# Last batch: retention key–value products split into half-head pieces on Pool, and the early expert plan on the Vector engine cut into finer pieces spread over the head-pair steps

A Trainium2 kernel in raw Bass, reviewed for correctness before it was run.

## The reference

~~~python
import numpy as np
import jax
import jax.numpy as jnp
def _softmax(x, axis=-1):
    return jax.nn.softmax(x, axis=axis)
def _gelu(x):
    return jax.nn.gelu(x, approximate=True)
def _silu(x):
    return jax.nn.silu(x)
def _sigmoid(x):
    return jax.nn.sigmoid(x)
def _layernorm(x, axis=-1, eps=1e-05):
    m = jnp.mean(x, axis=axis, keepdims=True)
    v = jnp.var(x, axis=axis, keepdims=True)
    return (x - m) / jnp.sqrt(v + eps)
def _scatter_add(tgt, idx, src, axis=0):
    return tgt.at[idx].add(src)
def _segment_sum(src, seg, n):
    return jax.ops.segment_sum(src, seg, n)
kernel_name = 'mk_decoder_preln_d1_seqx_r8_5bb291'
def setup_inputs(seed: int=0):
    np.random.seed(seed)
    _w = jnp.asarray
    def _rec_inputs():
        import jax
        import jax.numpy as jnp
        _rk = jax.random.key(seed)
        x = -0.0002928 + 1 * jax.random.normal(jax.random.fold_in(_rk, 1), (8, 256, 128), jnp.float32)
        _lenS = 256 - jax.random.randint(jax.random.fold_in(_rk, 7), (8,), 0, max(1, 256 // 4) + 1, jnp.int32)
        _lenS2 = 256 - jax.random.randint(jax.random.fold_in(_rk, 8), (8,), 0, max(1, 256 // 4) + 1, jnp.int32)
        _ctx_1024P = jax.random.normal(jax.random.fold_in(_rk, 11), (8, 16, 128), jnp.float32)
        _ctx_1024c = jax.random.dirichlet(jax.random.fold_in(_rk, 511), 0.3 * jnp.ones((16,), jnp.float32), (8, 256))
        _ctx_1024t = jnp.einsum('bsk,bkd->bsd', _ctx_1024c, _ctx_1024P)
        _ctx_1024t = _ctx_1024t * jax.lax.rsqrt(jnp.mean(jnp.square(_ctx_1024t)) + 1e-12) * 0.953939
        ctx_1024 = -1.39393e-06 + 0.999914 * (_ctx_1024t + 0.3 * jax.random.normal(jax.random.fold_in(_rk, 611), (8, 256, 128), jnp.float32))
        return (x, ctx_1024)
    x, ctx_1024 = _rec_inputs()
    def _L0_attn_setup():
        import jax, jax.numpy as jnp
        import numpy as np
        DIM = 128
        HEADS = 16
        DIM_HEAD = 64
        DIM_INNER = HEADS * DIM_HEAD
        SCALE = DIM_HEAD ** (-0.5)
        def rmsnorm(x, w):
            eps = jnp.asarray(jnp.finfo(x.dtype).eps, x.dtype)
            var = jnp.mean(jnp.square(x), axis=-1, keepdims=True)
            return x * jax.lax.rsqrt(var + eps) * w
        key = jax.random.key(seed)
        ks = jax.random.split(key, 6)
        tokens = jax.random.normal(ks[0], (2, 256, DIM), dtype=jnp.float32)
        norm_w = jnp.ones((DIM,), dtype=jnp.float32)
        Wq = jax.random.normal(ks[1], (DIM, DIM_INNER), dtype=jnp.float32) * 0.02
        Wkv = jax.random.normal(ks[2], (DIM, 2 * DIM_INNER), dtype=jnp.float32) * 0.02
        Wout = jax.random.normal(ks[3], (DIM_INNER, DIM), dtype=jnp.float32) * 0.02
        Wg = jax.random.normal(ks[4], (DIM, HEADS), dtype=jnp.float32) * 0.02
        return {'tokens': tokens, 'norm_w': norm_w, 'Wq': Wq, 'Wkv': Wkv, 'Wout': Wout, 'Wg': Wg}
    _L0_attn_all = _L0_attn_setup()
    _L0_attn_in = {k: v for k, v in _L0_attn_all.items() if k in ('norm_w', 'Wq', 'Wkv', 'Wout', 'Wg')}
    del _L0_attn_all
    def _L0_xattn_setup():
        import jax, jax.numpy as jnp
        import numpy as np
        import math
        HIDDEN = 128
        HEADS = 16
        HEAD = HIDDEN // HEADS
        SCALE_BASE = 512.0
        def _gammas(heads):
            return 1.0 - jnp.exp(jnp.linspace(math.log(1.0 / 32.0), math.log(1.0 / 512.0), heads))
        def _xpos(x, downscale):
            S, d = (x.shape[2], x.shape[3])
            half = d // 2
            base_scale = (jnp.arange(0, d, 2, dtype=jnp.float32) + 0.4 * d) / (1.4 * d)
            pos = jnp.arange(S, dtype=jnp.float32)
            scale = base_scale[None, :] ** (pos / SCALE_BASE)[:, None]
            if downscale:
                scale = 1.0 / scale
            inv_freq = 1.0 / 10000.0 ** (jnp.arange(half, dtype=jnp.float32) / half)
            sinusoid = pos[:, None] * inv_freq[None, :]
            sin = jnp.repeat(jnp.sin(sinusoid) * scale, 2, axis=-1)
            cos = jnp.repeat(jnp.cos(sinusoid) * scale, 2, axis=-1)
            x1 = x[..., ::2]
            x2 = x[..., 1::2]
            rot = jnp.stack([-x2, x1], axis=-1).reshape(x.shape)
            return x * cos + rot * sin
        def _decay_mask(S, gammas):
            n = jnp.arange(S)[:, None]
            m = jnp.arange(S)[None, :]
            diff = (n - m).astype(jnp.float32)
            mask = n >= m
            pw = jnp.maximum(diff, 0.0)[None, :, :]
            return jnp.where(mask[None, :, :], gammas[:, None, None] ** pw, 0.0)
        def retention_forward(Q, K, V):
            B, S, _ = Q.shape
            def split(x, hd):
                return x.reshape(B, S, HEADS, hd).transpose(0, 2, 1, 3)
            q = _xpos(split(Q, HEAD), downscale=False)
            k = _xpos(split(K, HEAD), downscale=True)
            v = split(V, HEAD)
            D = _decay_mask(S, _gammas(HEADS).astype(Q.dtype))
            scores = jnp.einsum('bhsd,bhtd->bhst', q, k) * D[None]
            out = jnp.einsum('bhst,bhtd->bhsd', scores, v)
            return out.transpose(0, 2, 1, 3).reshape(B, S, HEADS * HEAD)
        key = jax.random.key(seed)
        kq, kk, kv = jax.random.split(key, 3)
        B, S = (2, 256)
        return {'Q': jax.random.normal(kq, (B, S, HIDDEN), dtype=jnp.float32), 'K': jax.random.normal(kk, (B, S, HIDDEN), dtype=jnp.float32), 'V': jax.random.normal(kv, (B, S, HIDDEN), dtype=jnp.float32)}
    _L0_xattn_all = _L0_xattn_setup()
    _L0_xattn_in = {k: v for k, v in _L0_xattn_all.items() if k in ()}
    del _L0_xattn_all
    def _L0_ffn_setup():
        import jax, jax.numpy as jnp
        import numpy as np
        D = 128
        H = 512
        E = 12
        K = 3
        B, S = (1, 256)
        key = jax.random.key(seed)
        ks = jax.random.split(key, 6)
        scale = 0.02
        x = jax.random.normal(ks[0], (B, S, D), dtype=jnp.float32)
        Wg = jax.random.normal(ks[1], (D, E), dtype=jnp.float32) * scale
        Wup = jax.random.normal(ks[2], (E, D, H), dtype=jnp.float32) * scale
        bup = jax.random.normal(ks[3], (E, H), dtype=jnp.float32) * scale
        Wdown = jax.random.normal(ks[4], (E, H, D), dtype=jnp.float32) * scale
        bdown = jax.random.normal(ks[5], (E, D), dtype=jnp.float32) * scale
        return {'x': x, 'Wg': Wg, 'Wup': Wup, 'bup': bup, 'Wdown': Wdown, 'bdown': bdown}
    _L0_ffn_all = _L0_ffn_setup()
    _L0_ffn_in = {k: v for k, v in _L0_ffn_all.items() if k in ('Wg', 'Wup', 'bup', 'Wdown', 'bdown')}
    del _L0_ffn_all
    return {'x': x, 'ctx_1024': ctx_1024, 'L0_attn_norm_w': _L0_attn_in['norm_w'], 'L0_attn_Wq': _L0_attn_in['Wq'], 'L0_attn_Wkv': _L0_attn_in['Wkv'], 'L0_attn_Wout': _L0_attn_in['Wout'], 'L0_attn_Wg': _L0_attn_in['Wg'], 'L0_ffn_Wg': _L0_ffn_in['Wg'], 'L0_ffn_Wup': _L0_ffn_in['Wup'], 'L0_ffn_bup': _L0_ffn_in['bup'], 'L0_ffn_Wdown': _L0_ffn_in['Wdown'], 'L0_ffn_bdown': _L0_ffn_in['bdown']}
def reference(x, ctx_1024, L0_attn_norm_w, L0_attn_Wq, L0_attn_Wkv, L0_attn_Wout, L0_attn_Wg, L0_ffn_Wg, L0_ffn_Wup, L0_ffn_bup, L0_ffn_Wdown, L0_ffn_bdown):
    import jax
    import jax.numpy as jnp
    def _L0_attn_ref(tokens, norm_w, Wq, Wkv, Wout, Wg):
        import jax, jax.numpy as jnp
        import numpy as np
        DIM = 128
        HEADS = 16
        DIM_HEAD = 64
        DIM_INNER = HEADS * DIM_HEAD
        SCALE = DIM_HEAD ** (-0.5)
        def rmsnorm(x, w):
            eps = jnp.asarray(jnp.finfo(x.dtype).eps, x.dtype)
            var = jnp.mean(jnp.square(x), axis=-1, keepdims=True)
            return x * jax.lax.rsqrt(var + eps) * w
        b, n, _ = tokens.shape
        x = rmsnorm(tokens, norm_w)
        q = x @ Wq
        kv = x @ Wkv
        k, v = jnp.split(kv, 2, axis=-1)
        def split_heads(t):
            return t.reshape(b, n, HEADS, DIM_HEAD).transpose(0, 2, 1, 3)
        q, k, v = map(split_heads, (q, k, v))
        sim = jnp.einsum('bhid,bhjd->bhij', q, k) * SCALE
        causal_mask = jnp.triu(jnp.ones((n, n), dtype=bool), k=1)
        sim = jnp.where(causal_mask, jnp.asarray(-jnp.finfo(sim.dtype).max, sim.dtype), sim)
        attn = jax.nn.softmax(sim, axis=-1)
        out = jnp.einsum('bhij,bhjd->bhid', attn, v)
        gates = jax.nn.sigmoid(x @ Wg)
        gates = gates.transpose(0, 2, 1)[..., None]
        out = gates * out
        out = out.transpose(0, 2, 1, 3).reshape(b, n, DIM_INNER)
        return out @ Wout
    def _L0_xattn_ref(Q, K, V):
        import jax, jax.numpy as jnp
        import numpy as np
        import math
        HIDDEN = 128
        HEADS = 16
        HEAD = HIDDEN // HEADS
        SCALE_BASE = 512.0
        def _gammas(heads):
            return 1.0 - jnp.exp(jnp.linspace(math.log(1.0 / 32.0), math.log(1.0 / 512.0), heads))
        def _xpos(x, downscale):
            S, d = (x.shape[2], x.shape[3])
            half = d // 2
            base_scale = (jnp.arange(0, d, 2, dtype=jnp.float32) + 0.4 * d) / (1.4 * d)
            pos = jnp.arange(S, dtype=jnp.float32)
            scale = base_scale[None, :] ** (pos / SCALE_BASE)[:, None]
            if downscale:
                scale = 1.0 / scale
            inv_freq = 1.0 / 10000.0 ** (jnp.arange(half, dtype=jnp.float32) / half)
            sinusoid = pos[:, None] * inv_freq[None, :]
            sin = jnp.repeat(jnp.sin(sinusoid) * scale, 2, axis=-1)
            cos = jnp.repeat(jnp.cos(sinusoid) * scale, 2, axis=-1)
            x1 = x[..., ::2]
            x2 = x[..., 1::2]
            rot = jnp.stack([-x2, x1], axis=-1).reshape(x.shape)
            return x * cos + rot * sin
        def _decay_mask(S, gammas):
            n = jnp.arange(S)[:, None]
            m = jnp.arange(S)[None, :]
            diff = (n - m).astype(jnp.float32)
            mask = n >= m
            pw = jnp.maximum(diff, 0.0)[None, :, :]
            return jnp.where(mask[None, :, :], gammas[:, None, None] ** pw, 0.0)
        def retention_forward(Q, K, V):
            B, S, _ = Q.shape
            def split(x, hd):
                return x.reshape(B, S, HEADS, hd).transpose(0, 2, 1, 3)
            q = _xpos(split(Q, HEAD), downscale=False)
            k = _xpos(split(K, HEAD), downscale=True)
            v = split(V, HEAD)
            D = _decay_mask(S, _gammas(HEADS).astype(Q.dtype))
            scores = jnp.einsum('bhsd,bhtd->bhst', q, k) * D[None]
            out = jnp.einsum('bhst,bhtd->bhsd', scores, v)
            return out.transpose(0, 2, 1, 3).reshape(B, S, HEADS * HEAD)
        return retention_forward(Q, K, V)
    def _L0_ffn_ref(x, Wg, Wup, bup, Wdown, bdown):
        import jax, jax.numpy as jnp
        import numpy as np
        D = 128
        H = 512
        E = 12
        K = 3
        B, S = (1, 256)
        gate_logits = jnp.einsum('bsd,de->bse', x, Wg)
        topw, sel = jax.lax.top_k(gate_logits, K)
        topw = jax.nn.softmax(topw.astype(jnp.float32), axis=-1).astype(x.dtype)
        cw = jnp.einsum('bsk,bske->bse', topw, jax.nn.one_hot(sel, E, dtype=x.dtype))
        h = jax.nn.gelu(jnp.einsum('bsd,edh->ebsh', x, Wup) + bup[:, None, None, :], approximate=False)
        y = jnp.einsum('ebsh,ehd->ebsd', h, Wdown) + bdown[:, None, None, :]
        return jnp.einsum('bse,ebsd->bsd', cw, y)
    x = x + _L0_attn_ref(_layernorm(x, axis=-1), L0_attn_norm_w, L0_attn_Wq, L0_attn_Wkv, L0_attn_Wout, L0_attn_Wg)
    x = x + _L0_xattn_ref(_layernorm(x, axis=-1), ctx_1024, ctx_1024)
    x = x + _L0_ffn_ref(_layernorm(x, axis=-1), L0_ffn_Wg, L0_ffn_Wup, L0_ffn_bup, L0_ffn_Wdown, L0_ffn_bdown)
    return x
_drawn_inputs = setup_inputs
def setup_inputs(seed=0):
    import zlib
    import numpy as np
    out = dict(_drawn_inputs(seed))
    spreads = {'L0_attn_norm_w': (1.0, 0.6)}
    factors = {'L0_attn_Wq': 8.0,
     'L0_attn_Wkv': 8.0,
     'L0_attn_Wout': 8.0,
     'L0_attn_Wg': 8.0,
     'L0_ffn_Wg': 8.0,
     'L0_ffn_Wup': 8.0,
     'L0_ffn_bup': 64.0,
     'L0_ffn_Wdown': 8.0,
     'L0_ffn_bdown': 200.0}
    for name, (base, spread) in spreads.items():
        noise = np.random.default_rng([zlib.crc32(name.encode()), seed]).standard_normal(out[name].shape)
        drawn = base * np.exp(spread * noise) if base else spread * noise
        out[name] = jnp.asarray(drawn.astype(out[name].dtype))
    for name, factor in factors.items():
        out[name] = (out[name] * factor).astype(out[name].dtype)
    return out
~~~

## The kernel before

This version passed the check below.

Parts that the change does not touch are left out, as marked.

~~~python
from contextlib import ExitStack
import numpy as np
import concourse.bass as bass
from concourse import mybir
F32 = mybir.dt.float32
F32R = mybir.dt.float32r
BF16 = mybir.dt.bfloat16
I32 = mybir.dt.int32
ALU = mybir.AluOpType
ACT = mybir.ActivationFunctionType
AX = mybir.AxisListType
P = 128
B, S, D = 8, 256, 128
T = S // P
NT = B * T
H, DH = 16, 64
PAIRS = H // 2
BLOCKS = 3
RH, RD = 16, 8
HALF = RH * RD * RD // 2
E, HID, TOPK = 12, 512, 3
HC = HID // P
N = B * S
SLOTS = 256
HALVES = SLOTS // P
UNITS = (N * TOPK + E * (P - 1)) // P
EARLY = -(-((B - 2) * S * TOPK - E * (SLOTS - 1)) // SLOTS)
SMALL = E - 1
NEXT = -(-((B - 1) * S * TOPK - E * (SLOTS - 1)) // SLOTS)
LATE = -(-(UNITS - HALVES * NEXT - SMALL) // HALVES)
BIG = NEXT + LATE
PLAIN = NEXT
TILES = BIG + SMALL
DEPTH = 6
CAP = N + SLOTS
PAD = 2 * S + SLOTS
ROWS = E * CAP + SLOTS
ROW = D + 2
SKIP = 1 << 20
FOUT = 4
SCALE = DH ** -0.5
NEG = -3.0e38
FOUND = 3.0e38
LN_EPS = 1e-5
RMS_EPS = float(np.finfo(np.float32).eps)
ROOTS = "natural_log_exp_and_others"
GELUS = "gelu_and_others"
INPUT_SHIFT, RESIDUAL_SHIFT = 20, 40
MAX8 = 8
LGW = E + MAX8
def retention_tables():
# ... lines 52 to 59 left out
    sign = np.tile([-1.0, 1.0], half)
# ... lines 61 to 65 left out
    return np.stack(out).reshape(4, T, P, D).transpose(2, 0, 1, 3).astype(np.float32).copy()
def bc(ap, dim, n):
    shape = list(ap.shape)
    return ap.unsqueeze(dim).broadcast_to(shape[:dim] + [n] + shape[dim:])
def decoder(nc, x, ctx, norm_w, wq, wkv, wout, wg, f_wg, f_wup, f_bup, f_wdown, f_bdown, tables, out):
    with ExitStack() as stack:
        def sb(name, shape, dt=F32):
            return stack.enter_context(nc.sbuf_tensor(name, shape, dt))
        def bank(name):
            return stack.enter_context(nc.psum_tensor(name, [P, 512], F32))
        def sem(name):
            return stack.enter_context(nc.semaphore(name))
# ... lines 78 to 203 left out
        with ExitStack() as first:
            def early(name, shape):
                return first.enter_context(nc.sbuf_tensor(name, shape, F32R))
# ... lines 207 to 224 left out
        sc = stack.enter_context(nc.psum_tensor("sc", [P, 3, 512], F32))
# ... lines 226 to 249 left out
        FIRST, OTHERS = slice(0, P), slice(P, H * DH)
        LAST_CHAIN = 3
# ... lines 252 to 282 left out
        xs = nc.dram_tensor("tokens_by_expert", (ROWS, ROW), F32, kind="Internal").ap()
        ys = nc.dram_tensor("results_by_token", (TOPK * N, D), F32, kind="Internal").ap()
# ... lines 285 to 304 left out
        def _(sp):
# ... lines 306 to 310 left out
            sp.dma_start(tab[:, :, :, :], tables).then_inc(ld_tab, 16)
            sp.dma_start(ctx_b[:, :, :], ctx[0].rearrange("(t p) d -> p t d", p=P)).then_inc(ld_ctx, 16)
            sp.dma_start(wout_sb[:, :, :], wout.rearrange("(c p) d -> p c d", p=P)).then_inc(ld_wo, 16)
            sp.dma_start(fwg_sb[:, :], f_wg).then_inc(ld_wo, 16)
# ... lines 315 to 320 left out
            with sp.Fori(0, B - 1) as i:
                sp.wait_ge(p_kv, at((i, 1), T, 0))
                sp.dma_start(ctx_b[:, :, :], ctx_v[bass.ds(i + 1, 1)].rearrange("a p t d -> p (a t) d")).then_inc(ld_ctx, 16)
            def load(n):
                u = n % DEPTH
# ... lines 326 to 340 left out
            with sp.Fori(0, E) as i:
                r = sp.value_load(pad_row[0:1, bass.ds(i, 1)], min_val=0, max_val=E * CAP - PAD)
                sp.dma_start(xs[bass.ds(r, PAD), :].rearrange("(a p) w -> p a w", p=P), padding[:, :, :]).then_inc(padded, 16)
            sp.wait_ge(v_first, 1)
            for n in range(EARLY):
                load(n)
# ... lines 347 to 373 left out
        def _(pool):
# ... lines 375 to 391 left out
            exact = dict(allow_small_or_imprecise_dtypes=True)
            pool.iota(region[:, :], [[CAP, E]], base=0, channel_multiplier=0, **exact).then_inc(tables_ready, 1)
            pool.iota(steps256[:, :], [[SLOTS, N // SLOTS]], base=0, channel_multiplier=0, **exact).then_inc(tables_ready, 1)
            pool.iota(steps128[:, :], [[P, N // P]], base=0, channel_multiplier=0, **exact).then_inc(tables_ready, 1)
            pool.iota(tau[:, :], [[1, LATE]], base=0, channel_multiplier=0, **exact).then_inc(tables_ready, 1)
            pool.iota(result_row[:, :, :], [[P, T], [N, TOPK]], base=0, channel_multiplier=1).then_inc(tables_ready, 1)
            pool.memset(padding[:, :, 0:D], 0.0)
            pool.memset(padding[:, :, D + 1:ROW], 0.0).then_inc(tables_ready, 1)
            pool.iota(padding[:, :, D:D + 1].bitcast(I32), [[0, PAD // P], [0, 1]], base=SKIP, channel_multiplier=0).then_inc(tables_ready, 1)
            pool.affine_select(out=upto[:, :, :], in_=upto[:, :, :], compare_op=ALU.is_ge, fill=0.0, base=0,
                               pattern=[[1, E], [-1, E]], channel_multiplier=0).then_inc(tables_ready, 1)
            pool.wait_ge(tables_ready, 7)
            pool.dma_start(xs[E * CAP:ROWS, :].rearrange("(a p) w -> p a w", p=P), padding[:, 0:SLOTS // P, :]).then_inc(dispatched, 16)
            pool.memset(spare_p[:, :], 0.0).then_inc(p_cell, 1)
            pool.wait_ge(ld_tab, 16)
            pool.wait_ge(v_split, 5)
            LINKS = 3 + 1 + 3
            BASE = 6
            def rotate(b, link0, src, dst, which):
                c, s = tab[:, 2 * which], tab[:, 2 * which + 1]
                def pairs(a):
                    return a.rearrange("p t (n two) -> p t n two", two=2)
                pool.tensor_tensor(kq1[:, :, :], src[:, :, :], c, ALU.mult).then_inc(p_chain, 1)
                for a, o in ((0, 1), (1, 0)):
                    pool.tensor_tensor(pairs(kq2[:, :, :])[:, :, :, a], pairs(src[:, :, :])[:, :, :, o],
                                       pairs(s)[:, :, :, a], ALU.mult).then_inc(p_chain, 1)
                pool.wait_ge(p_chain, at(b, LINKS, BASE + link0 + 3))
                return pool.tensor_tensor(dst[:, :, :], kq1[:, :, :], kq2[:, :, :], ALU.add)
            def keys(b, at_b, link0):
                pool.wait_ge(ld_ctx, at(b, 16, 16))
                rotate(at_b, link0, ctx_b, kt, 1).then_inc(p_chain, 1)
            def outer(b):
                wait(pool, pe_RET, at(b, 4, 0))
                keys(b, b, 0)
                pool.wait_ge(p_chain, at(b, LINKS, BASE + 4))
                for t in range(T):
                    products(t, kv).then_inc(p_kv, 1)
            def products(t, into):
                k = kt[:, t, :].rearrange("p (h d) -> p h d", h=RH)
                v = ctx_b[:, t, :].rearrange("p (h e) -> p h e", h=RH)
                o = into[:, t, :, :].rearrange("p a (h d e) -> p (a h) d e", d=RD, e=RD)
                return pool.tensor_tensor(o, bc(k, 3, RD), bc(v, 2, RD), ALU.mult)
            def retained(b, t):
                for half in range(2):
                    pool.wait_ge(v_ret, at(b, 4, 2 * t + half + 1))
                    n = 2 * (2 * t + half)
                    q4, q2 = sum4[:, :, :], sum2[:, :, :]
                    pr = prod[:, half, :].rearrange("p (n d) -> p n d", d=RD)
                    pool.tensor_tensor(q4, pr[:, :, 0:4], pr[:, :, 4:8], ALU.add).then_inc(p_sum, 1)
                    pool.wait_ge(p_sum, at(b, 8, n + 1))
                    pool.tensor_tensor(q2, q4[:, :, 0:2], q4[:, :, 2:4], ALU.add).then_inc(p_sum, 1)
                    pool.wait_ge(p_sum, at(b, 8, n + 2))
                    pool.tensor_tensor(ret[:, t, half * 64:(half + 1) * 64], q2[:, :, 0], q2[:, :, 1], ALU.add).then_inc(p_ret, 1)
            def queries(b, link0=4):
                if b == B - 2:
                    pool.wait_ge(p_chain, at(b, LINKS, BASE + link0))
                pool.wait_ge(v_xn2, at(b, 1, 1))
                rotate(b, link0, xn2, qt, 0).then_inc(p_q, 1)
            def carry(n):
                return pool.tensor_tensor(spare_p[:, n:n + 1], tri[:, 0:1], tri[:, 0:1], ALU.mult)
            def pack(b):
                pool.wait_ge(v_xn3, at(b, 1, 1))
                wait(pool, dispatched, at(b, 16 * T * TOPK, 16))
                carry(0)
                for t in range(T):
                    ins = pool.tensor_copy(packed[:, t, :, 0:D], bc(xn3[:, t, :], 1, TOPK))
                ins.then_inc(p_pack, 1)
            def send(b, n):
# ... lines 460 to 463 left out
            def begin(b):
# ... lines 465 to 467 left out
                pool.wait_ge(p_pack, at(b, 1, 1))
                carry(1)
            def dispatch(b):
                begin(b)
                for n in range(T * TOPK):
                    send(b, n)
            def keep(b):
                pool.wait_ge(v_x2, at(b, 1, 1))
                carry(2)
                pool.tensor_copy(x_all[:, bass.ds(tile_of(b, 0), T), :], x2b[:, :, :]).then_inc(p_keep, 1)
            def first_half(b, cur):
                begin(b)
                send(b, 0)
                pool.wait_ge(v_norm, at(cur, PAIRS, 1))
                carry(4)
                send(b, 1)
                pool.wait_ge(v_nm, at(cur, PAIRS, 4))
                carry(5)
                send(b, 2)
            def batch(b, older):
                queries(b)
                if older is not None:
                    send(older, 3)
                for t in range(T):
                    retained(b, t)
                    if older is not None:
                        send(older, 4 + t)
                keep(b)
                pack(b)
                outer(after(b))
                first_half(b, after(after(b)))
            outer(0)
            batch(0, None)
            with pool.Fori(0, B - 3) as i:
                batch((i, 1), (i, 0))
            keys(B - 1, B - 2, 4)
            queries(B - 2, 8)
            send(B - 3, 3)
            retained(B - 2, 0)
            send(B - 3, 4)
            retained(B - 2, 1)
            send(B - 3, 5)
            products(0, kv_last).then_inc(p_kv, 1)
            keep(B - 2)
            products(1, kv_last).then_inc(p_kv, 1)
            pack(B - 2)
            def scatter(n):
                u = n % DEPTH
                pool.wait_ge(p_cell, n + 1)
                pool.wait_ge(f_y, n + 1)
                carry(3).then_inc(p_cell, 1)
                for a in range(halves(n)):
                    pool.indirect_dma_start(
                        out=ys, out_offset=bass.IndirectOffsetOnAxis(ap=row_i[:, u, a:a + 1], axis=0),
                        in_=y_sb[:, u, a, :], in_offset=None,
                        bounds_check=TOPK * N - 1, oob_is_err=False).then_inc(scattered[u], 16)
            begin(B - 2)
            for n in range(3):
                send(B - 2, n)
            queries(B - 1)
            send(B - 2, 3)
            retained(B - 1, 0)
            scatter(0)
            send(B - 2, 4)
            keep(B - 1)
            send(B - 2, 5)
# ... lines 534 to 539 left out
        def _(act):
# ... lines 541 to 571 left out
            def probs(b, s):
                act.wait_ge(v_nm, at(b, PAIRS, s + 1))
                w = s % 2
                for h in (1, 0):
# ... lines 576 to 589 left out
            def kv_high(b, t):
                act.wait_ge(p_kv, at(b, T, t + 1))
                act.activation(kv_hi[:, t, :, :], kv[:, t, :, :], ACT.Copy).then_inc(a_kv, 1)
            def step(cur, prev, nxt, s):
                split = cur is not None and prev is not None and s == 2
                if prev is not None and s in (4, 7):
# ... lines 596 to 667 left out
            def up_high(n):
# ... lines 669 to 671 left out
                if n == 0:
                    act.wait_ge(v_first, 1)
                    act.wait_ge(ld_up, 16)
                if n == EARLY:
# ... lines 676 to 717 left out
        def _(pe):
            pe.wait_ge(consts, 1)
            def x_T(b):
# ... lines 721 to 723 left out
                ins.then_inc(pe_XT, 1)
            def split_product(o, lhs, rhs, last):
                for n, (l, m) in enumerate(((0, 0), (0, 1), (1, 0))):
                    ins = pe.matmul(o, lhs[l], rhs[m], start=(n == 0), stop=(last and n == 2), skip_group_check=True)
                return ins
            def qk_of(b, s, nxt):
                if s == 0:
                    pe.wait_ge(v_xlo, at(b, 1, 1))
                if s == 1:
                    pe.wait_ge(a_xT, at(b, 1, 1))
                if nxt is not None and s == 5:
                    pe.wait_ge(a_xN, at(nxt, 1, 1))
                if b == 0 and s < 2:
                    pe.wait_ge(v_split, 2 * (s + 1))
# ... lines 738 to 831 left out
            def state(b, t, half):
# ... lines 833 to 840 left out
                if b == B - 1:
                    if n == 0:
                        pe.wait_ge(p_kv, at(b, T, T))
                    if t:
                        pe.matmul(o[:, :], ones[:, :], kv_last[:, 0, half, :], start=True, stop=False)
                    pe.matmul(o[:, :], tri[:, :], kv_last[:, t, half, :], start=(t == 0), stop=True).then_inc(pe_RET, 1)
                    return
                if half == 0:
# ... lines 849 to 864 left out
            def counts(cur, b):
# ... lines 866 to 873 left out
                pe.matmul(o[2], ones16[:, :], hit16[:, 1, :], start=False, stop=True).then_inc(pe_CNT, 1)
            def step(cur, prev, nxt, older, s):
                if cur is not None:
                    scores(cur, s)
# ... lines 878 to 907 left out
                if older is not None:
                    counts(cur, older)
            def batch(cur, prev, nxt):
                for s in range(1, PAIRS):
                    step(cur, prev, nxt, None, s)
# ... lines 913 to 953 left out
            def down(n):
                if n == 0:
                    pe.wait_ge(v_first, 1)
                    pe.wait_ge(ld_dn, E * 16)
                if n == EARLY:
# ... lines 959 to 1008 left out
        def _(dve):
# ... lines 1010 to 1017 left out
            LEFT, RIGHT = slice(0, DH), slice(DH, P)
# ... lines 1019 to 1040 left out
            def first_scale(k, a, z):
                dve.tensor_scalar(ms[:, a:z], mv[:, a:z, 1], 1.0 + RMS_EPS, LN_EPS * RMS_EPS, ALU.mult, ALU.add).then_inc(v_mean2, 1)
                dve.wait_ge(v_mean2, k + 1)
                dve.wait_ge(a_guess1, k + 1)
# ... lines 1045 to 1049 left out
            CHAIN = 32
            sent = [0]
            def chain(i=None):
                def link(ins, carry=False):
                    sent[0] += 1
                    ins.then_inc(v_chain, 1)
# ... lines 1056 to 1066 left out
            def maxima(b, s):
                dve.wait_ge(pe_S, at(b, PAIRS, s + 1))
                w = s % 2
                dve.tensor_reduce(nmx[:, w, 0, :], sc[:, w:w + 2, S:S + P], AX.X, ALU.max, negate=True)
                dve.tensor_reduce(nmx[:, w, 1, :], sc[:, w:w + 2, 0:S], AX.X, ALU.max, negate=True).then_inc(v_nm, 1)
            def x_low(b):
                dve.wait_ge(a_xN, at(b, 1, 1))
                dve.tensor_tensor(xN_lo[:, :], xN[:, :], xN_hi[:, :], ALU.subtract).then_inc(v_xlo, 1)
            def ratio(b, s, link):
                if s == 0:
# ... lines 1077 to 1081 left out
                dve.tensor_tensor(rg[:, s % 2, :, :].rearrange("p t (h d) -> p t h d", h=2), bc(rr[:, :, :], 3, DH),
                                  bc(gate[:, :, 2 * s:2 * s + 2], 3, DH), ALU.mult).then_inc(v_rg, 1)
            def scale_out(b, s):
                dve.wait_ge(pe_PV, at(b, PAIRS, s + 1))
                dve.tensor_tensor(oT[:, s, :, :], ob[:, 0:S].rearrange("p (t i) -> p t i", t=T),
                                  pT[:, s % 2, :, BLOCKS * P:], ALU.mult).then_inc(v_norm, 1)
            def v_out(b, n, src, t, half):
                dve.wait_ge(pe_V, at(b, 4, n))
# ... lines 1090 to 1113 left out
            def kv_low(b, t):
                dve.wait_ge(a_kv, at(b, T, t + 1))
                dve.tensor_tensor(kv_lo[:, t, :, :], kv[:, t, :, :], kv_hi[:, t, :, :], ALU.subtract).then_inc(v_kv, 1)
            def read_state(b, t, half):
                n = 2 * t + half
# ... lines 1119 to 1124 left out
                dve.tensor_tensor(prod[:, half, :].rearrange("p (h e d) -> p h e d", h=8, e=RD),
                                  state_bank(b, half)[:, :].rearrange("p (h d e) -> p h e d", h=8, d=RD),
                                  bc(q, 2, RD), ALU.mult).then_inc(v_ret, 1)
            def add_state(t, half, link):
                link(dve.tensor_reduce(ret[:, t, half * 64:(half + 1) * 64], prod[:, half, :].rearrange("p (n d) -> p n d", d=RD), AX.X, ALU.add))
# ... lines 1130 to 1140 left out
            def route_a(b, link):
                dve.wait_ge(pe_LG, at(b, 1, 1))
                dve.tensor_tensor(lg[:, :, 0:E], xb[:, 0:T * E].rearrange("p (t e) -> p t e", t=T),
                                  bc(brs3[:, :], 2, E), ALU.mult).then_inc(v_lg, 1)
                dve.wait_ge(consts_v, 3)
                dve.wait_ge(v_lg, at(b, 1, 1))
                for t in range(T):
                    ins = dve.max(top[:, t, :], lg[:, t, :])
                link(ins)
                dve.tensor_tensor(dl[:, :, :], lg[:, :, 0:E], bc(top[:, :, 0], 2, E), ALU.subtract).then_inc(v_dl, 1)
            def choose(link):
                link(dve.tensor_copy(pick[:, :, 0:TOPK], top[:, :, 0:TOPK]), carry=True)
                for t in range(T):
                    ins = dve.match_replace(rep[:, t, :], pick[:, t, :], lg[:, t, :], FOUND)
# ... lines 1155 to 1157 left out
            def route_b(b, link):
                dve.wait_ge(pe_CNT, at(b, 1, 1))
                link(dve.tensor_tensor(place[:, :, :], xb[:, 64:64 + T * E].rearrange("p (t e) -> p t e", t=T),
                                       bc(filled[:, :], 1, T), ALU.add))
                dve.tensor_tensor(slot1[:, :, :], place[:, :, :], hit[:, :, :], ALU.mult)
                dve.tensor_tensor(filled[:, :], filled[:, :], xb[:, 64 + T * E:64 + 3 * E], ALU.add).then_inc(v_filled, 1)
                dve.wait_ge(a_el, at(b, 1, 1))
                link(dve.tensor_tensor(hw[:, :, :], hit[:, :, :], el[:, :, :], ALU.mult))
                link(dve.tensor_reduce(es[:, :], hw[:, :, :], AX.X, ALU.add))
                link(dve.reciprocal(er[:, :], es[:, :]))
                dve.tensor_tensor(cwb[:, :, :], hw[:, :, :], bc(er[:, :], 2, E), ALU.mult)
            def route_c(b, link):
                dve.wait_ge(v_filled, at(b, 1, 2))
                dve.memset(spare[:, :], 0.0)
                for t in range(T):
                    ins = dve.max(last3[:, t, :], slot1[:, t, :])
                wait(dve, dispatched, at(b, 16 * T * TOPK, 16))
                link(ins)
                dve.tensor_scalar(slot_i[:, :, :], last3[:, :, 0:TOPK], -1.0, None, ALU.add)
                link(dve.tensor_tensor(same[:, :, :, :], bc(slot1[:, :, :], 2, TOPK), bc(last3[:, :, 0:TOPK], 3, E), ALU.is_equal))
                dve.tensor_copy(packed[:, :, :, D].bitcast(I32), result_row[:, :, :])
                link(dve.tensor_tensor(samew[:, :, :, :], same[:, :, :, :], bc(cwb[:, :, :], 2, TOPK), ALU.mult))
                dve.tensor_reduce(packed[:, :, :, D + 1], samew[:, :, :, :], AX.X, ALU.add).then_inc(v_slot, 1)
                link(dve.tensor_scalar(result_row[:, :, :], result_row[:, :, :], float(S), None, ALU.add))
            def step(cur, prev, nxt, older, s, link):
                if (w := lagged(cur, prev, s, 1)) and (s != 2 if cur is not None else s < 1):
                    ratio(*w, link)
                if cur is not None:
                    maxima(cur, s)
                    if s == 4 and nxt is not None:
                        x_low(nxt)
                if older is not None and s == 0:
                    choose(link)
                if cur is None and s == 0:
                    tokens(0)
                if older is not None and s == 1 and cur is not None:
                    route_b(older, link)
                if prev is not None:
                    if s == 2 and cur is not None:
                        for t in range(T):
                            kv_low(prev, t)
                    if s == 3:
                        first_residual(prev, link)
                    if s in (4, 5):
                        read_state(prev, s - 4, 0)
                    if s == 6:
                        second_residual(prev, link)
                    if s == 7:
                        deviation(prev, 1, link)
                        route_a(prev, link)
                if (cur is not None or prev is not None) and (w := lagged(cur, prev, s, 2)) and (cur is not None or s < 2):
                    scale_out(*w)
                if older is not None and s == 1 and cur is None:
                    route_b(older, link)
                if cur is not None and s == 1:
                    v_out(cur, 1, zb, 1, 1)
                    v_out(cur, 3, tb[0], 0, 1)
                if prev is not None:
                    if s in (4, 5):
                        read_state(prev, s - 4, 1)
                    if s == 4:
                        deviation(prev, 0, link)
                if older is not None and s == 0:
                    scale_third()
                if cur is not None and s == 1:
                    ratio(cur, 1, link)
                if older is not None and s == 1:
                    route_c(older, link)
            def batch(cur, prev, nxt, link):
                for s in range(2, PAIRS):
                    step(cur, prev, nxt, None, s, link)
                    if s == 2 and nxt is not None:
                        norm_in(nxt)
                for s in range(2):
                    step(nxt, cur, None, prev, s, link)
            def low_q(c):
                dve.scalar_tensor_tensor(wqk_lo[:, 0, c], wq_sb[:, c], SCALE, wqk_hi[:, 0, c], ALU.mult, ALU.subtract).then_inc(v_split, 1)
            def low_k(c):
                dve.tensor_tensor(wqk_lo[:, 1, c], wkv_sb[:, c], wqk_hi[:, 1, c], ALU.subtract).then_inc(v_split, 1)
            norm_in(0)
            dve.wait_ge(tables_ready, 8)
            dve.tensor_copy(filled[:, :], region[:, :]).then_inc(v_filled, 1)
            dve.wait_ge(a_wqk, 1)
            low_q(FIRST)
# ... lines 1242 to 1249 left out
            dve.wait_ge(a_hi_wv, 1)
            dve.tensor_tensor(wv_lo[:, :], wkv_sb[:, H * DH:], wv_hi[:, :], ALU.subtract).then_inc(v_split, 1)
            dve.wait_ge(ld_xs, 16)
            n1[0] += 1
# ... lines 1254 to 1264 left out
            M = N // SLOTS
            def tile_ends(link, todo):
                link(dve.tensor_tensor(uptot[:, :, :], upto[:, :, :], bc(todo, 1, E), ALU.mult))
                link(dve.tensor_reduce(ends[:, :], uptot[:, :, :], AX.X, ALU.add))
            def first_rows(link, total, size):
                link(dve.tensor_tensor(begun[:, :], total, ends[:, :], ALU.subtract))
                link(dve.scalar_tensor_tensor(base[:, 0:E], begun[:, :], float(size), region[:, :], ALU.mult, ALU.add))
                link(dve.tensor_tensor(jump[:, :], base[:, 1:E + 1], base[:, 0:E], ALU.subtract))
            def experts_past(link, n):
                link(dve.tensor_tensor(past[:, 0:n, :], bc(ends[:, :], 1, n), bc(tau[:, 0:n], 2, E), ALU.is_le))
                link(dve.tensor_tensor(moved[:, 0:n, :], past[:, 0:n, :], bc(jump[:, :], 1, n), ALU.mult))
            def tile_rows(link, n, table, size):
                dve.tensor_reduce(eid[:, 0:n], past[:, 0:n, :], AX.X, ALU.add)
                link(dve.tensor_reduce(rows[:, 0:n], moved[:, 0:n, :], AX.X, ALU.add))
                dve.tensor_scalar(table[:, 1, :], eid[:, 0:n], float(E - 1), None, ALU.min)
                link(dve.scalar_tensor_tensor(rows[:, 0:n], tau[:, 0:n], float(size), rows[:, 0:n], ALU.mult, ALU.add))
                return dve.tensor_scalar(table[:, 0, :], rows[:, 0:n], base[:, 0:1], float(E * CAP), ALU.add, ALU.min)
            def early_plan(part, link):
                if part == 0:
                    link(dve.scalar_tensor_tensor(count[:, :], filled[:, :], float(1 - SLOTS), region[:, :], ALU.add, ALU.subtract))
                    link(dve.tensor_tensor(more[:, :, :], bc(count[:, :], 2, M), bc(steps256[:, :], 1, E), ALU.is_gt))
                    link(dve.tensor_reduce(whole[:, :], more[:, :, :], AX.X, ALU.add))
                if part == 1:
                    tile_ends(link, whole[:, :])
                    link(dve.tensor_tensor(ahead[:, :], ends[:, :], whole[:, :], ALU.subtract))
                    link(dve.tensor_scalar(ahead[:, :], ahead[:, :], -1.0, float(EARLY), ALU.mult, ALU.add))
                    link(dve.scalar_tensor_tensor(used[:, :], ahead[:, :], 0.0, whole[:, :], ALU.max, ALU.min))
                if part == 2:
                    first_rows(link, whole[:, :], SLOTS)
                    experts_past(link, EARLY)
                    tile_rows(link, EARLY, first_plan, SLOTS).then_inc(v_first, 1)
            def later_plan(part, link):
                if part == 0:
                    link(dve.scalar_tensor_tensor(count[:, :], filled[:, :], float(1 - SLOTS), region[:, :], ALU.add, ALU.subtract))
                    link(dve.tensor_tensor(more[:, :, :], bc(count[:, :], 2, M), bc(steps256[:, :], 1, E), ALU.is_gt))
                    link(dve.tensor_reduce(whole[:, :], more[:, :, :], AX.X, ALU.add))
                    link(dve.tensor_tensor(tiles_of[:, :], whole[:, :], used[:, :], ALU.subtract))
                if part == 1:
                    tile_ends(link, tiles_of[:, :])
                    first_rows(link, whole[:, :], SLOTS)
                if part == 2:
                    experts_past(link, NEXT - EARLY)
                    tile_rows(link, NEXT - EARLY, next_plan, SLOTS).then_inc(v_next, 1)
                if part == 3:
                    take(link, NEXT - EARLY)
            def take(link, tiles):
                link(dve.tensor_tensor(ahead[:, :], tiles_of[:, :], ends[:, :], ALU.subtract))
                link(dve.tensor_scalar(ahead[:, :], ahead[:, :], float(tiles), 0.0, ALU.add, ALU.max))
                link(dve.tensor_tensor(ahead[:, :], ahead[:, :], tiles_of[:, :], ALU.min))
                link(dve.tensor_tensor(used[:, :], used[:, :], ahead[:, :], ALU.add))
            def late_plan(part, link):
                if part == 0:
                    link(dve.scalar_tensor_tensor(count[:, :], filled[:, :], float(-P), region[:, :], ALU.add, ALU.subtract))
                    link(dve.tensor_tensor(more[:, :, :], bc(count[:, :], 2, M), bc(steps256[:, :], 1, E), ALU.is_gt))
                    link(dve.tensor_reduce(whole[:, :], more[:, :, :], AX.X, ALU.add))
                    link(dve.tensor_tensor(tiles_of[:, :], whole[:, :], used[:, :], ALU.subtract))
                if part == 1:
                    tile_ends(link, tiles_of[:, :])
                    first_rows(link, whole[:, :], SLOTS)
                if part == 2:
                    experts_past(link, LATE)
                    tile_rows(link, LATE, plan, SLOTS).then_inc(v_plan, 1)
            def late_small_plan(part, link):
                if part == 0:
                    link(dve.tensor_tensor(count[:, :], filled[:, :], region[:, :], ALU.subtract))
                    link(dve.tensor_tensor(more128[:, :, :], bc(count[:, :], 2, N // P), bc(steps128[:, :], 1, E), ALU.is_gt))
                    link(dve.tensor_reduce(units[:, :], more128[:, :, :], AX.X, ALU.add))
                if part == 1:
                    take(link, LATE)
                    link(dve.scalar_tensor_tensor(tiles_of[:, :], used[:, :], float(-HALVES), units[:, :], ALU.mult, ALU.add))
                if part == 2:
                    tile_ends(link, tiles_of[:, :])
                if part == 3:
# ... lines 1338 to 1354 left out
            def tokens(n):
                u = n % DEPTH
                table, k = place_of(n)
                if not plain(n):
                    dve.wait_ge(f_hi, n + 1)
                    dve.tensor_tensor(xgT_lo[:, n % 2, :], ffn_T[:, 0:SLOTS], xgT_hi[:, n % 2, :], ALU.subtract)
                if n == 0:
                    dve.wait_ge(v_first, 1)
                if n == EARLY:
                    dve.wait_ge(v_next, 1)
                if n == NEXT:
# ... lines 1366 to 1372 left out
                elif n >= PLAIN:
                    dve.wait_ge(f_w, n + 1)
                    dve.tensor_tensor(wup_lo[:, n % 2, :], wup_all[:, bass.ds(expert[n], 1), :].rearrange("p a n -> p (a n)"), wup_hi[:, n % 2, :], ALU.subtract).then_inc(f_xg, 1)
                if n >= DEPTH:
                    dve.wait_ge(scattered[u], results_before(n))
                a = slice(0, halves(n))
                if plain(n):
                    dve.wait_ge(ld_e[u], (n // DEPTH + 1) * 16)
                dve.tensor_copy(row_i[:, u, a], xg[:, u, a, D].bitcast(I32))
                dve.tensor_copy(weight[:, u, a], xg[:, u, a, D + 1]).then_inc(f_row, 1)
            def results(n):
                u = n % DEPTH
                if n == 0:
                    dve.wait_ge(ld_bd, 16)
                dve.wait_ge(f_dn, n + 1)
                h = halves(n)
                link(dve.tensor_tensor(y_sb[:, u, 0:h, :], ffn_out(n)[:, 0:h * D].rearrange("p (a d) -> p a d", a=h),
                                  bdn_sb[:, bass.ds(expert[n], 1), :].broadcast_to([P, h, D]), ALU.add))
                for a in range(h):
                    ins = dve.tensor_scalar(y_sb[:, u, a, :], y_sb[:, u, a, :], weight[:, u, a:a + 1], None, ALU.mult)
                ins.then_inc(f_y, 1)
            b = B - 1
            link = chain()
            for s in range(2, PAIRS):
                if s == 2:
                    dve.wait_ge(v_filled, B - 1)
                    dve.tensor_copy(pad_row[:, :], filled[:, :]).then_inc(v_pad, 1)
                step(b, b - 1, None, None, s, link)
                if s in (2, 3, 5):
                    early_plan((2, 3, 5).index(s), link)
            for s in range(2):
                step(None, b, None, b - 1, s, link)
            later_plan(0, link)
            first_residual(b, link)
            tokens(1)
            deviation(b, 0, link)
            read_state(b, 0, 0)
            read_state(b, 0, 1)
            tokens(2)
            results(0)
            later_plan(1, link)
            for half in range(2):
                read_state(b, 1, half)
                dve.wait_ge(v_ret, at(b, 4, half + 3))
                add_state(1, half, link)
                if half == 0:
                    later_plan(2, link)
            second_residual(b, link)
            tokens(3)
            deviation(b, 1, link)
            route_a(b, link)
            choose(link)
            scale_third()
            results(1)
# ... lines 1427 to 1432 left out
            for n in range(LAST_CHAIN + 1, TILES):
                fresh = n + 1 in (EARLY, NEXT)
                if fresh:
                    results(n - 1)
                if n + 1 < TILES:
                    tokens(n + 1)
                if n in (LAST_CHAIN + 1, LAST_CHAIN + 2):
                    late_plan(n - LAST_CHAIN, link)
                if EARLY <= n < EARLY + 7:
                    late_small_plan(n - EARLY, link)
                if not fresh:
                    results(n - 1)
# ... lines 1445 to 1459 left out
_INS = ['x', 'ctx_1024', 'L0_attn_norm_w', 'L0_attn_Wq', 'L0_attn_Wkv', 'L0_attn_Wout', 'L0_attn_Wg', 'L0_ffn_Wg',
        'L0_ffn_Wup', 'L0_ffn_bup', 'L0_ffn_Wdown', 'L0_ffn_bdown']
def kernel(**inputs):
# ... lines 1463 to 1469 left out
    for name, a in arrays.items():
        args.append(nc.dram_tensor(name, a.shape, mybir.dt.from_np(a.dtype), kind="ExternalInput").ap())
    args.append(nc.dram_tensor("out_0", (B, S, D), F32, kind="ExternalOutput").ap())
# ... lines 1473 to 1476 left out
~~~

## The change

During the last attention batch, the Pool engine's large outer products for `kv_last` are cut into four half-head pieces. Each is released by a `v_nm` count, so that it runs in a chosen step and fits between the retention sums of the previous batch. The Vector engine's early routing plan is cut into seven parts, of which parts 1 to 5 fill gaps inside steps 4 to 6. The bookkeeping for `used` moves after the attention steps, because only the later plan reads it, and it now reuses `begun` instead of subtracting again.

~~~diff
--- before.py
+++ after.py
@@ -430,8 +430,16 @@
                 k = kt[:, t, :].rearrange("p (h d) -> p h d", h=RH)
                 v = ctx_b[:, t, :].rearrange("p (h e) -> p h e", h=RH)
                 o = into[:, t, :, :].rearrange("p a (h d e) -> p (a h) d e", d=RD, e=RD)
                 return pool.tensor_tensor(o, bc(k, 3, RD), bc(v, 2, RD), ALU.mult)
+            def last_products(s, t, half):
+                pool.wait_ge(v_nm, at(B - 1, PAIRS, s + 1))
+                carry(6)
+                heads = slice(half * (RH // 2) * RD, (half + 1) * (RH // 2) * RD)
+                k = kt[:, t, heads].rearrange("p (h d) -> p h d", h=RH // 2)
+                v = ctx_b[:, t, heads].rearrange("p (h e) -> p h e", h=RH // 2)
+                o = kv_last[:, t, half, :].rearrange("p (h d e) -> p h d e", d=RD, e=RD)
+                return pool.tensor_tensor(o, bc(k, 3, RD), bc(v, 2, RD), ALU.mult)
             def retained(b, t):
                 for half in range(2):
                     pool.wait_ge(v_ret, at(b, 4, 2 * t + half + 1))
                     n = 2 * (2 * t + half)
@@ -502,15 +510,17 @@
                 batch((i, 1), (i, 0))
             keys(B - 1, B - 2, 4)
             queries(B - 2, 8)
             send(B - 3, 3)
+            last_products(4, 0, 0)
             retained(B - 2, 0)
             send(B - 3, 4)
+            last_products(5, 0, 1).then_inc(p_kv, 1)
             retained(B - 2, 1)
             send(B - 3, 5)
-            products(0, kv_last).then_inc(p_kv, 1)
+            last_products(6, 1, 0)
             keep(B - 2)
-            products(1, kv_last).then_inc(p_kv, 1)
+            last_products(7, 1, 1).then_inc(p_kv, 1)
             pack(B - 2)
             def scatter(n):
                 u = n % DEPTH
                 pool.wait_ge(p_cell, n + 1)
@@ -1179,8 +1189,9 @@
                 link(dve.tensor_tensor(samew[:, :, :, :], same[:, :, :, :], bc(cwb[:, :, :], 2, TOPK), ALU.mult))
                 dve.tensor_reduce(packed[:, :, :, D + 1], samew[:, :, :, :], AX.X, ALU.add).then_inc(v_slot, 1)
                 link(dve.tensor_scalar(result_row[:, :, :], result_row[:, :, :], float(S), None, ALU.add))
             def step(cur, prev, nxt, older, s, link):
+                last = cur is not None and prev is not None and nxt is None
                 if (w := lagged(cur, prev, s, 1)) and (s != 2 if cur is not None else s < 1):
                     ratio(*w, link)
                 if cur is not None:
                     maxima(cur, s)
@@ -1199,15 +1210,21 @@
                     if s == 3:
                         first_residual(prev, link)
                     if s in (4, 5):
                         read_state(prev, s - 4, 0)
+                        if last:
+                            early_plan(2 * s - 7, link)
                     if s == 6:
                         second_residual(prev, link)
+                        if last:
+                            early_plan(5, link)
                     if s == 7:
                         deviation(prev, 1, link)
                         route_a(prev, link)
                 if (cur is not None or prev is not None) and (w := lagged(cur, prev, s, 2)) and (cur is not None or s < 2):
                     scale_out(*w)
+                if last and s in (4, 5):
+                    early_plan(2 * s - 6, link)
                 if older is not None and s == 1 and cur is None:
                     route_b(older, link)
                 if cur is not None and s == 1:
                     v_out(cur, 1, zb, 1, 1)
@@ -1285,15 +1302,21 @@
                     link(dve.tensor_tensor(more[:, :, :], bc(count[:, :], 2, M), bc(steps256[:, :], 1, E), ALU.is_gt))
                     link(dve.tensor_reduce(whole[:, :], more[:, :, :], AX.X, ALU.add))
                 if part == 1:
                     tile_ends(link, whole[:, :])
-                    link(dve.tensor_tensor(ahead[:, :], ends[:, :], whole[:, :], ALU.subtract))
-                    link(dve.tensor_scalar(ahead[:, :], ahead[:, :], -1.0, float(EARLY), ALU.mult, ALU.add))
+                if part == 2:
+                    link(dve.tensor_tensor(begun[:, :], whole[:, :], ends[:, :], ALU.subtract))
+                    link(dve.scalar_tensor_tensor(base[:, 0:E], begun[:, :], float(SLOTS), region[:, :], ALU.mult, ALU.add))
+                if part == 3:
+                    link(dve.tensor_tensor(jump[:, :], base[:, 1:E + 1], base[:, 0:E], ALU.subtract))
+                    link(dve.tensor_tensor(past[:, 0:EARLY, :], bc(ends[:, :], 1, EARLY), bc(tau[:, 0:EARLY], 2, E), ALU.is_le))
+                if part == 4:
+                    link(dve.tensor_tensor(moved[:, 0:EARLY, :], past[:, 0:EARLY, :], bc(jump[:, :], 1, EARLY), ALU.mult))
+                if part == 5:
+                    tile_rows(link, EARLY, first_plan, SLOTS).then_inc(v_first, 1)
+                if part == 6:
+                    link(dve.tensor_scalar(ahead[:, :], begun[:, :], float(EARLY), None, ALU.add))
                     link(dve.scalar_tensor_tensor(used[:, :], ahead[:, :], 0.0, whole[:, :], ALU.max, ALU.min))
-                if part == 2:
-                    first_rows(link, whole[:, :], SLOTS)
-                    experts_past(link, EARLY)
-                    tile_rows(link, EARLY, first_plan, SLOTS).then_inc(v_first, 1)
             def later_plan(part, link):
                 if part == 0:
                     link(dve.scalar_tensor_tensor(count[:, :], filled[:, :], float(1 - SLOTS), region[:, :], ALU.add, ALU.subtract))
                     link(dve.tensor_tensor(more[:, :, :], bc(count[:, :], 2, M), bc(steps256[:, :], 1, E), ALU.is_gt))
@@ -1397,12 +1420,13 @@
                 if s == 2:
                     dve.wait_ge(v_filled, B - 1)
                     dve.tensor_copy(pad_row[:, :], filled[:, :]).then_inc(v_pad, 1)
                 step(b, b - 1, None, None, s, link)
-                if s in (2, 3, 5):
-                    early_plan((2, 3, 5).index(s), link)
+                if s == 2:
+                    early_plan(0, link)
             for s in range(2):
                 step(None, b, None, b - 1, s, link)
+            early_plan(6, link)
             later_plan(0, link)
             first_residual(b, link)
             tokens(1)
             deviation(b, 0, link)
~~~

## The check

The check is the build for the chip, then a run in the instruction-level simulator with its race detector on. The run must end, and the outputs must be finite and agree with the reference within bounds. The ways it can end:

A. it passes
B. a data race: two accesses to the same memory (SBUF, PSUM or DRAM) that nothing orders, a PSUM bank conflict among them
C. a semaphore race: a wait that different increments can meet, or an increment or clear that is not ordered with a wait and can change what the wait sees
D. deadlock or hang: instructions wait on each other for ever, whether the build finds the cycle, the simulator stops, or the run times out
E. NaN or inf turns up in an output or on the way
F. wrong values: finite, but they differ from the reference by more than the check allows
G. a read of memory that was never written or still holds another tile's data, or an access out of bounds
H. the build refuses the kernel: no space, an operand or instruction that the hardware rules do not allow, or a check of the builder such as low-precision accumulation
I. the chip stops the program with an error

## The review, before the run

**Values of the early plan.** Part 2 gives `begun = whole - ends`. Part 6 gives `ahead = begun + EARLY`, which equals the old `-(ends - whole) + EARLY`. Parts 2 to 5 are `first_rows`, `experts_past` and `tile_rows` unrolled. The order is part 0 at s=2, parts 1 and 2 at s=4, 3 and 4 at s=5, 5 at s=6, with 6 after the two tail steps. Nothing shown writes `begun`, `whole` or `ends` before part 6, and `later_plan(0)` reads `used` after it. Safe.

**Order on the Vector engine.** Every value that crosses parts goes through `link`. The closing `tile_rows` write carries `v_first` as before. Safe.

**The `last` flag.** It is also true in `step(nxt, cur, None, prev, s, link)`, but there s is only 0 or 1, so no plan part runs. `early_plan` is bound before the final loop calls it. Safe.

**Shapes.** `heads` covers 64 columns, giving operands of [P, 8, 8, 8]. `kv_last[:, t, half, :]` holds 512 = 8·8·8 values. Head `8*half + h` lands where the old `(a h)` view put it. Safe.

**Inputs of the products.** `queries(B - 2, 8)` first waits for `p_chain` at link 8, which covers the write of `kt` by `keys(B - 1, B - 2, 4)`. `ctx_b` was awaited inside `keys`. Safe.

**`p_kv`.** There are still two increments, on the second half of each t. PE waits for `at(b, T, T)` before reading `kv_last`. In-order completion covers the unsignalled first halves. Safe.

**Deadlock.** Maxima for s=4, 5, 6 and 7 precede the Vector work of the same step that needs Pool. The `v_ret` and `p_ret` exchanges can follow. `v_first` moves from after step 5 to inside step 6. No shown dependency of steps 5 to 6 on its waiters closes a cycle.

**Earlier first write of `kv_last`.** It used to follow all of `retained(B - 2, 1)`; now it follows only `v_nm` for s=4. This matters only if its space is shared with a buffer still being read. The allocation is not shown, so a small doubt remains.

**`spare_p` width.** Cells 0 to 5 were in use and `carry(6)` needs a seventh column. The declaration is not shown, so this is a small build risk.

**Least trusted: the four writes of `spare_p[:, 6:7]`.** Every `last_products` call runs `carry(6)` on the same cell. The old code treats a repeated write or an overwrite on Pool as needing a completion wait:
- `scatter` chains its `carry(3)` writes with `pool.wait_ge(p_cell, n + 1)` and `.then_inc(p_cell, 1)`.
- `first_half` uses distinct cells 4 and 5.
- `queries` at `b == B - 2` waits for `p_chain` before overwriting `kq1` and `kq2`, although it reads nothing that those links produced.

These waits make sense only if program order alone does not satisfy the race detector.

Pair by pair:
- s=4 to s=5: `retained(B - 2, 0)` lies between. Its `p_sum` waits are met by Pool instructions after the first carry, so the pair is ordered.
- s=5 to s=6: `retained(B - 2, 1)` does the same.
- s=6 to s=7: only the product and `keep(B - 2)` lie between. `keep` waits for `v_x2`, and the next call waits for `v_nm` = 7·8 + 8 = 64. Both come from the Vector engine. `second_residual(B - 2)` depends at most on `p_ret`, which was raised before the third carry. `maxima(b, 7)` waits for `pe_S`.

The third carry has no increment, and neither does its product `last_products(6, 1, 0)`. The first Pool signal after it is `p_keep`, and no shown wait on `p_keep` leads to either count. Two writes of one cell therefore stand with no semaphore path between them. Program order and equal partitions would give the same bytes, so values would survive; a detector that wants a semaphore would report a race.

What could save it is a detector that accepts same-engine write-after-write. The `p_cell` chain argues against that.

A 0.27, B 0.59, C 0.02, D 0.03, E 0.01, F 0.02, G 0.01, H 0.05, I 0.00

Forecast: B

## The result

The version failed with a data race.

~~~text
RaceCondition: Single-core race (core 0)
WRITE(spare_p) without proper synchronization with prior op WRITE(spare_p) which is Pool instruction #274, but this WRITE is only synchronized with Pool instructions through #272.
Prior Instruction I-1051 :  PL TensorTensor wait:S[v_nm]>=63 out=[dt.float32@spare_p_set+6:[[9, 128], [1, 1]]] in=[dt.float32@tri_set:[[128, 128], [1, 1]], dt.float32@tri_set:[[128, 128], [1, 1]]] op=AluOpType.mult 
Current Instruction I-1057 :  PL TensorTensor wait:S[v_nm]>=64 out=[dt.float32@spare_p_set+6:[[9, 128], [1, 1]]] in=[dt.float32@tri_set:[[128, 128], [1, 1]], dt.float32@tri_set:[[128, 128], [1, 1]]] op=AluOpType.mult 
~~~

## The repair

A later version passed the same check. Against the failing version:

~~~diff
--- before.py
+++ after.py
@@ -427,19 +427,18 @@
                 for t in range(T):
                     products(t, kv).then_inc(p_kv, 1)
             def products(t, into):
                 k = kt[:, t, :].rearrange("p (h d) -> p h d", h=RH)
                 v = ctx_b[:, t, :].rearrange("p (h e) -> p h e", h=RH)
                 o = into[:, t, :, :].rearrange("p a (h d e) -> p (a h) d e", d=RD, e=RD)
                 return pool.tensor_tensor(o, bc(k, 3, RD), bc(v, 2, RD), ALU.mult)
             def last_products(s, t, half):
                 pool.wait_ge(v_nm, at(B - 1, PAIRS, s + 1))
-                carry(6)
                 heads = slice(half * (RH // 2) * RD, (half + 1) * (RH // 2) * RD)
                 k = kt[:, t, heads].rearrange("p (h d) -> p h d", h=RH // 2)
                 v = ctx_b[:, t, heads].rearrange("p (h e) -> p h e", h=RH // 2)
                 o = kv_last[:, t, half, :].rearrange("p (h d e) -> p h d e", d=RD, e=RD)
                 return pool.tensor_tensor(o, bc(k, 3, RD), bc(v, 2, RD), ALU.mult)
             def retained(b, t):
                 for half in range(2):
                     pool.wait_ge(v_ret, at(b, 4, 2 * t + half + 1))
                     n = 2 * (2 * t + half)
~~~

## Why

**The fault.** `last_products` begins with `carry(6)`, and `carry` writes one cell: `return pool.tensor_tensor(spare_p[:, n:n + 1], tri[:, 0:1], tri[:, 0:1], ALU.mult)`. The tail of the Pool program calls `last_products` four times, for s = 4, 5, 6 and 7, so `spare_p[:, 6:7]` is written four times. No increment is attached to any of these writes.

**Which two writes collide.** The wait in the function is `at(B - 1, PAIRS, s + 1)`. With B = 8 and PAIRS = 8, this is 7·8 + 7 = 63 for s = 6 and 64 for s = 7. The message names the prior write with `wait:S[v_nm]>=63` and the current one with `wait:S[v_nm]>=64`, both at `spare_p_set+6`. They are the carries of `last_products(6, 1, 0)` and `last_products(7, 1, 1)`.

**Why nothing orders them.** The checker wants a semaphore path from the completion of the first write to the start of the second. Program order on Pool alone does not satisfy it.
- The first carry has no increment. The product behind it, from `last_products(6, 1, 0)`, has none either.
- The next Pool signal is the `p_keep` of `keep(B - 2)`. The tool's result shows that it does not reach the count `v_nm` = 64 that the second carry waits for.
- The waits in between are on `v_x2` in `keep` and then on `v_nm`. `maxima` on the Vector engine raises `v_nm`; the line that raises `v_x2` is omitted, and its name points to the same engine. Of Pool's work, they prove only what the Vector engine had waited for, directly or through another engine, before it raised them.

The tool puts that horizon at Pool instruction #272, two short of the carry at #274. This fits the last addition of `retained(B - 2, 1)`, which raises `p_ret`, with the single DMA of `send(B - 3, 5)` as #273. The body of `send` and the Vector wait on `p_ret` are among the omitted lines, so that identification is an inference.

**The other pairs.** Between s = 4 and s = 5 stands `retained(B - 2, 0)`, and between s = 5 and s = 6 stands `retained(B - 2, 1)`. In both, Pool waits on `p_sum` counts raised by Pool additions issued after the earlier carry. The message complains about neither pair.

**The repair.** It deletes one line, `carry(6)`, and nothing else. Cell 6 then has no repeated writer in the printed lines, so the conflicting pair no longer exists. The wait `pool.wait_ge(v_nm, at(B - 1, PAIRS, s + 1))` remains and now stands directly before the product. The four products write different parts of `kv_last[:, t, half, :]`, so they need no order among themselves.

This cures the reported conflict rather than hiding it, because no printed line reads `spare_p` and no result depended on the carry.

The split of `early_plan` into seven parts, the flag `last`, the later computation of `used` and the moved `p_kv` increments are unchanged in the version that passed. None of them was a fault.

**What stays open.** Giving the four calls separate cells, or chaining them through a semaphore as `scatter` does with `p_cell`, should also satisfy the checker; not run. The row step of 9 in the message suggests that `spare_p` has nine columns, so at most cells 6, 7 and 8 would be free without widening it.

## On a chip

Probably only the checker objects: both instructions write the same product of `tri` to the same cell, and no printed line reads it. The Trainium skill's "GPSIMD Engine Reference" says that each Pool core serves its own 16 partitions and begins an instruction only after finishing its share of the one before, so the same core would write each partition's cell twice in order. No chip run is shown.

## The review in hindsight

The review forecast B and named the exact cell and pair. The deciding step was to go through the four `carry(6)` calls pair by pair and ask which semaphore proves the earlier write complete: "The third carry has no increment, and neither does its product `last_products(6, 1, 0)`." The two earlier pairs were cleared correctly through the `p_sum` waits inside `retained`. The third was left with only counts raised by the Vector engine, computed to the same 64 that the tool prints.

The remaining question, whether the checker accepts repeated writes from one engine, was answered from the code: `scatter` chains its own `carry(3)` writes with `pool.wait_ge(p_cell, n + 1)`. That was sound evidence, and the result agrees with it.

The small build risk over the width of `spare_p` is not borne out: the row step of 9 in the message leaves room for cell 6. The doubt over the earlier first write of `kv_last` is closed by the repaired version, which keeps that order and passed.

## What to carry to other kernels

When a helper that writes a scratch cell is called more than once, go through each pair of consecutive calls and find the semaphore that proves the earlier write complete before the later one starts. The race detector in this run did not accept program order on one engine for two writes of one cell, though no printed line reads it. Of an engine's own earlier work, a wait on another engine's counter covers only what that other engine had waited for, directly or through further engines, before it raised the count. If the scratch write serves nothing, put the wait directly before the real instruction and drop the write.
